# Gated windowed cross-attention followed by a routed expert-bias mixture

A Trainium2 kernel in raw Bass, and a series of changes to it. Each change is traced through the code, then its result is given.

The kernel walks the sequence in chunks of 512 columns, four chunks to a batch, and every engine runs its own `step(b, c, par)` over the same `walk`. In one step the tensor engine projects queries for the current chunk, scores it against its keys, finishes attention and the output projection for the chunk before, and projects values and keys for the chunk two ahead. The scalar engine copies and splits results out of PSUM, the vector engine does softmax reductions, transposes, residuals and router arithmetic, the gpsimd engine computes low parts, normalisation and inverse roots, and the sync engine moves data. A batch's router mixture is added later, for channel group 0 in chunk 3 of the next batch and for group 1 in chunk 0 of the batch after that. Only counting semaphores order the engines, and `done` and `final` turn a chunk and an index into the count to wait for.

## The kernel

This version passes the check below.

~~~python
from contextlib import ExitStack
import concourse.bass as bass
from concourse import mybir
F32 = mybir.dt.float32
F32R = mybir.dt.float32r
BF16 = mybir.dt.bfloat16
F16 = mybir.dt.float16
I32 = mybir.dt.int32
ALU = mybir.AluOpType
ACT = mybir.ActivationFunctionType
AX = mybir.AxisListType.X
P = 128
SUB = 32
HPG = 4
WINDOW = 16
LEFT = WINDOW // 2
KEYS = 48
CHUNK = 512
NB = CHUNK // SUB
HALF = NB // 2
UNITS = 4
EPS = 1e-5
NEG = -1e30
RSQRT_SEED = 0x5F3759DF
SCORE_SLOTS = 4
TOP = 2.0 ** 14
TINY = 1e-30
def gated_window_attention_and_router(nc, x, ctx, g_xattn, g_ffn, wqT, bq, wkT, bk, wvT, bv, woT, bo,
                                      wrT, rbias, experts, out):
    B, C, T = x.shape
    G = C // P
    NCH = T // CHUNK
    N = B * NCH
    E = wrT.shape[1]
    TB = CHUNK // P
    HD = C // 8
    SCALE = float(HD) ** -0.5
    assert HD == SUB and G == 2 and NCH == 4 and HPG * HD == P and B % 2 == 0
    with ExitStack() as stack:
        def sb(name, shape, dt=F32):
            return stack.enter_context(nc.sbuf_tensor(name, shape, dt))
        def bank(name):
            return stack.enter_context(nc.psum_tensor(name, [P, 512], F32))
        def sem(name):
            return stack.enter_context(nc.semaphore(name))
        x_in = sb("x_in", [P, G, T])
        x_hi = sb("x_hi", [P, G, CHUNK], F32R)
        x_lo = sb("x_lo", [P, G, CHUNK], F32R)
        c_in = sb("c_in", [P, G, CHUNK])
        c_hi = sb("c_hi", [P, G, CHUNK], F32R)
        c_lo = sb("c_lo", [P, G, CHUNK], F32R)
        x_res = sb("x_res", [P, G, CHUNK])
        wq_raw = sb("wq_raw", [P, G, C])
        w_hi = {k: sb(f"w{k}_hi", [P, G, C], F32R) for k in "qkvo"}
        w_lo = {k: sb(f"w{k}_lo", [P, G, C], F32R) for k in "qkvo"}
        bias = {k: sb(f"b{k}_col", [P, G]) for k in "qkvo"}
        keys = sb("keys", [P, G, LEFT + T + LEFT])
        values = sb("values", [P, G, LEFT + T + SUB - LEFT])
        q_diag = sb("q_diag", [P, G, NB, P])
        v_pair = sb("v_pair", [P, G, CHUNK + SUB])
        v_diag = sb("v_diag", [P, G, NB + 1, P])
        v_max = sb("v_max", [P, G, NCH])
        v_top = sb("v_top", [P, G])
        v_unscale = sb("v_unscale", [P, 2, G])
        v_scale = sb("v_scale", [P, G])
        score = sb("score", [P, SCORE_SLOTS, HALF, KEYS])
        prob = sb("prob", [P, 2, HALF, 2 * SUB])
        prob_t = sb("prob_t", [P, G, NB * 2 * SUB])
        att_hi = sb("att_hi", [P, G, CHUNK], F32R)
        att_lo = sb("att_lo", [P, G, CHUNK], F32R)
        x1 = [sb(f"x1_{i}", [P, G, T]) for i in range(2)]
        x1_t = sb("x1_t", [P, G, TB, P])
        ones = x1_t[:, 0, 0, :]
        wr = sb("wr", [P, T // P, E])
        ex = sb("ex", [E + 1, T])
        ident = sb("ident", [P, P])
        ident_b = sb("ident_b", [P, P], BF16)
        mask = sb("mask", [P, HALF, KEYS], BF16)
        wr_sum = sb("wr_sum", [P, E])
        rb = sb("rb", [P, E])
        gates = sb("gates", [P, 2])
        gate_a = sb("gate_a", [P, 1])
        gate_f = sb("gate_f", [P, 1])
        st_in = sb("st_in", [P, G, NCH, 6])
        st_x1 = sb("st_x1", [P, G, NCH, 6])
        mv_in = sb("mv_in", [P, G, 2])
        mv_x1 = sb("mv_x1", [P, G, 2])
        half_var = sb("half_var", [P, G])
        rs_in = sb("rs_in", [P, G])
        rs_x1 = sb("rs_x1", [P, G])
        nt = sb("nt", [P, G])
        pad = sb("pad", [P, 6])
        pool_pad = sb("pool_pad", [P, 1])
        neg_mean_in = sb("neg_mean_in", [P, G])
        neg_mean_x1 = sb("neg_mean_x1", [P, G])
        neg_max = sb("neg_max", [P, UNITS, HALF])
        p_sum = sb("p_sum", [P, UNITS, HALF])
        p_inv = sb("p_inv", [P, UNITS, HALF])
        lg = sb("lg", [P, G, 2, E])
        top = sb("top", [P, G, 8])
        neg_top = sb("neg_top", [P, G])
        z_all = sb("z_all", [P, G, 2])
        z_inv = sb("z_inv", [P, G])
        w_sum = sb("w_sum", [P, G])
        row_a = sb("row_a", [P, G])
        wd = sb("wd", [P, G, E + 1])
        wd_t = sb("wd_t", [E + 1, G, P])
        ps_s = [bank(f"ps_s{i}") for i in range(2)]
        ps_a = [bank(f"ps_a{i}") for i in range(G)]
        ps_j = [bank(f"ps_j{i}") for i in range(2)]
        ps_t = bank("ps_t")
        ps_r = bank("ps_r")
        ctx_in = sem("ctx_in")
        x_ld = [sem(f"x_ld{i}") for i in range(NCH)]
        res_in = sem("res_in")
        out_st = [sem(f"out_st{i}") for i in range(G)]
        w_ld = sem("w_ld")
        consts = sem("consts")
        zeros = sem("zeros")
        w_high = sem("w_high")
        w_low = sem("w_low")
        gate_rdy = sem("gate_rdy")
        sum_mm = sem("sum_mm")
        sum_rdy = sem("sum_rdy")
        av_mm = sem("av_mm")
        s_mm = sem("s_mm")
        o_mm = sem("o_mm")
        q_mm = sem("q_mm")
        v_mm = sem("v_mm")
        k_mm = sem("k_mm")
        t_mm = sem("t_mm")
        r_mm = sem("r_mm")
        wt_mm = sem("wt_mm")
        mix_mm = sem("mix_mm")
        xh_rdy = sem("xh_rdy")
        ch_rdy = sem("ch_rdy")
        xc_rdy = sem("xc_rdy")
        vh_rdy = sem("vh_rdy")
        ph_rdy = sem("ph_rdy")
        ah_rdy = sem("ah_rdy")
        e_rdy = sem("e_rdy")
        q_rdy = sem("q_rdy")
        v_rdy = sem("v_rdy")
        k_rdy = sem("k_rdy")
        xt_rdy = sem("xt_rdy")
        le_rdy = sem("le_rdy")
        wt_rdy = sem("wt_rdy")
        wqh_rdy = sem("wqh_rdy")
        xl_rdy = sem("xl_rdy")
        al_rdy = sem("al_rdy")
        vd_rdy = sem("vd_rdy")
        vm_rdy = sem("vm_rdy")
        vs_rdy = sem("vs_rdy")
        vl_rdy = sem("vl_rdy")
        mx_rdy = sem("mx_rdy")
        sh_rdy = sem("sh_rdy")
        su_rdy = sem("su_rdy")
        iv_rdy = sem("iv_rdy")
        pt_rdy = sem("pt_rdy")
        x1_rdy = sem("x1_rdy")
        st1_rdy = sem("st1_rdy")
        st2_rdy = sem("st2_rdy")
        ln1_rdy = sem("ln1_rdy")
        ln2_rdy = sem("ln2_rdy")
        small = sem("small")
        root1 = sem("root1")
        root2 = sem("root2")
        aggr1 = sem("aggr1")
        aggr2 = sem("aggr2")
        wsum_rdy = sem("wsum_rdy")
        lg_rdy = sem("lg_rdy")
        wd_rdy = sem("wd_rdy")
        wql_rdy = sem("wql_rdy")
        fin_rdy = sem("fin_rdy")
        cl_rdy = sem("cl_rdy")
        pm_rdy = sem("pm_rdy")
        pl_rdy = sem("pl_rdy")
        def done(per, b, c, off, i):
            return b * (per * NCH) + (per * (c + off) + i + 1)
        def live(b, c, off):
            return not isinstance(b, int) or 0 <= NCH * b + c + off < N
        def final(b, g, j):
            return (b + 1) * (NCH * G) + NCH * g + j + 1
        def finishing(b, c):
            if c == 3 and seq(b - 1):
                return 0, 1
            if c == 0 and seq(b - 2):
                return 1, 2
            return None
        def seq(b):
            return not isinstance(b, int) or 0 <= b < B
        def need(eng, s, value):
            if not isinstance(value, int) or value > 0:
                eng.wait_ge(s, value)
        def walk(eng, step):
            for c in (2, 3):
                step(-1, c, 1)
            for b in range(2):
                for c in range(NCH):
                    step(b, c, b % 2)
            with eng.Fori(2, B - 3, 2) as b:
                for c in range(NCH):
                    step(b, c, 0)
                for c in range(NCH):
                    step(b + 1, c, 1)
            for b in range(B - 2, B + 1):
                for c in range(NCH):
                    step(b, c, b % 2)
            step(B + 1, 0, 1 - B % 2)
        def place(c, off):
            return (c + off) % NCH, (c + off) // NCH
        def cols(ch):
            return slice(ch * CHUNK, (ch + 1) * CHUNK)
        def part(words, k):
            v = words.bitcast(F16)
            axes = " ".join(f"a{i}" for i in range(len(v.shape) - 1))
            return v.rearrange(f"{axes} (n k) -> {axes} n k", k=2)[..., k]
        block = stack.enter_context(nc.Block())
        @block.sync
        def _(sp):
            sp.dma_start(x_in[:, :, cols(0)], x[0, :, cols(0)].rearrange("(g p) t -> p g t", g=G)).then_inc(x_ld[0], 16)
            sp.dma_start(c_in[:], ctx[0, :, cols(0)].rearrange("(g p) t -> p g t", g=G)).then_inc(ctx_in, 16)
            for ch in range(1, NCH):
                sp.dma_start(x_in[:, :, cols(ch)],
                             x[0, :, cols(ch)].rearrange("(g p) t -> p g t", g=G)).then_inc(x_ld[ch], 16)
            sp.dma_start(wq_raw[:], wqT.rearrange("(g p) o -> p g o", g=G)).then_inc(w_ld, 16)
            for i, w in enumerate((wkT, wvT, woT)):
                sp.dma_start(x1[1][:, :, i * C:(i + 1) * C], w.rearrange("(g p) o -> p g o", g=G)).then_inc(w_ld, 16)
            for k, v in zip("qkvo", (bq, bk, bv, bo)):
                sp.dma_start(bias[k][:], v).then_inc(w_ld, 16)
            sp.dma_start(gates[:, 0:1], g_xattn.partition_broadcast(P)).then_inc(w_ld, 16)
            sp.dma_start(gates[:, 1:2], g_ffn.partition_broadcast(P)).then_inc(w_ld, 16)
            sp.dma_start(rb[:], rbias.partition_broadcast(P)).then_inc(w_ld, 16)
            sp.dma_start(wr[:], wrT.rearrange("(n p) e -> p n e", p=P)).then_inc(w_ld, 16)
            sp.dma_start(ex[0:E, :], experts).then_inc(w_ld, 16)
            def address(ap):
                if not isinstance(ap.offset, int):
                    sp.to_reg(ap.offset * 4)
                return ap
            def step(b, c, par):
                if live(b, c, 0):
                    rows_in = address(x[b, :, cols(c)].rearrange("(g p) t -> p g t", g=G))
                    need(sp, x1_rdy, done(2, b, c, -1, 1))
                    sp.dma_start(x_res[:], rows_in).then_inc(res_in, 16)
                if finishing(b, c):
                    g, back = finishing(b, c)
                    rows_out = address(out[b - back, g * P:(g + 1) * P, :])
                    need(sp, fin_rdy, final(b - back, g, NCH - 1))
                    sp.dma_start(rows_out, x1[par if back == 2 else 1 - par][:, g, :]).then_inc(out_st[g], 16)
                if live(b, c, 3) and live(b, c, 2):
                    ch, db = place(c, 3)
                    rows_in = address(ctx[b + db, :, cols(ch)].rearrange("(g p) t -> p g t", g=G))
                    need(sp, cl_rdy, done(1, b, c, 2, 0))
                    sp.dma_start(c_in[:], rows_in).then_inc(ctx_in, 16)
                if live(b, c, 5) and live(b, c, 1):
                    ch, db = place(c, 5)
                    rows_in = address(x[b + db, :, cols(ch)].rearrange("(g p) t -> p g t", g=G))
                    need(sp, xl_rdy, done(1, b, c, 1, 0))
                    sp.dma_start(x_in[:, :, cols(ch)], rows_in).then_inc(x_ld[ch], 16)
            walk(sp, step)
            for g in range(G):
                sp.wait_ge(out_st[g], 16 * (B + 1))
            sp.wait_ge(w_ld, 16 * 13)
        @block.gpsimd
        def _(pool):
            pool.memset(keys[:], 0.0).then_inc(zeros, 1)
            pool.memset(values[:], 0.0).then_inc(zeros, 1)
            pool.memset(ident[:], 0.0).then_inc(consts, 1)
            pool.memset(ident_b[:], 0.0).then_inc(consts, 1)
            pool.memset(mask[:], 0.0).then_inc(consts, 1)
            pool.wait_ge(consts, 3)
            pool.affine_select(out=ident[:], in_=ident[:], compare_op=ALU.not_equal, fill=1.0, base=0,
                               pattern=[[-1, P]], channel_multiplier=1).then_inc(consts, 1)
            pool.affine_select(out=ident_b[:], in_=ident_b[:], compare_op=ALU.not_equal, fill=1.0, base=0,
                               pattern=[[-1, P]], channel_multiplier=1).then_inc(consts, 1)
            pool.wait_ge(consts, 5)
            for h in range(HPG):
                m = mask[SUB * h:SUB * (h + 1)]
                pool.affine_select(out=m, in_=m, compare_op=ALU.is_ge, fill=NEG, base=0,
                                   pattern=[[0, HALF], [1, KEYS]], channel_multiplier=-1).then_inc(consts, 1)
                pool.wait_ge(consts, 6 + 2 * h)
                pool.affine_select(out=m, in_=m, compare_op=ALU.is_ge, fill=NEG, base=WINDOW - 1,
                                   pattern=[[0, HALF], [-1, KEYS]], channel_multiplier=1).then_inc(consts, 1)
                pool.wait_ge(consts, 7 + 2 * h)
            pool.memset(ones, 1.0).then_inc(consts, 1)
            pool.memset(q_diag[:], 0.0).then_inc(zeros, 1)
            pool.memset(v_diag[:], 0.0).then_inc(zeros, 1)
            pool.memset(prob[:], 0.0).then_inc(zeros, 1)
            pool.wait_ge(zeros, 5)
            pool.memset(ex[E:E + 1, :], 1.0).then_inc(consts, 1)
            pool.wait_ge(consts, 15)
            NEWTON = 15
            def inverse_root(chain, base, mv, rs, neg_mean, ready):
                k = [0]
                def link(ins):
                    k[0] += 1
                    ins.then_inc(chain, 1)
                    pool.wait_ge(chain, base + k[0])
                    pool.tensor_tensor(pool_pad[:], ident[:, 0:1], ident[:, 0:1], ALU.mult)
                link(pool.tensor_scalar(half_var[:], mv[:, :, 1], EPS, None, ALU.add))
                link(pool.tensor_scalar(rs[:].bitcast(I32), half_var[:].bitcast(I32), -0.5, float(RSQRT_SEED),
                                       ALU.mult, ALU.add))
                link(pool.tensor_scalar(half_var[:], half_var[:], -0.5, None, ALU.mult))
                for _ in range(3):
                    link(pool.tensor_tensor(nt[:], rs[:], rs[:], ALU.mult))
                    link(pool.tensor_tensor(nt[:], nt[:], half_var[:], ALU.mult))
                    link(pool.tensor_scalar(nt[:], nt[:], 1.5, None, ALU.add))
                    link(pool.tensor_tensor(rs[:], rs[:], nt[:], ALU.mult))
                assert k[0] == NEWTON
                pool.tensor_scalar(neg_mean[:], mv[:, :, 0], -1.0, None, ALU.mult).then_inc(ready, 1)
            def ln1(b):
                need(pool, aggr1, (b + 1) * (G + 1))
                pool.tensor_tensor(pool_pad[:], ident[:, 0:1], ident[:, 0:1], ALU.mult)
                inverse_root(root1, b * NEWTON, mv_in, rs_in, neg_mean_in, ln1_rdy)
            ln1(0)
            def step(b, c, par):
                if c == 3 and seq(b + 1) and live(b, c, 0):
                    ln1(b + 1)
                def x_low():
                    ch, _ = place(c, 1)
                    need(pool, xh_rdy, done(1, b, c, 1, 0))
                    pool.tensor_tensor(x_lo[:], x_in[:, :, cols(ch)], x_hi[:], ALU.subtract).then_inc(xl_rdy, 1)
                if live(b, c, 1) and c < 3:
                    x_low()
                if live(b, c, 2):
                    need(pool, ch_rdy, done(1, b, c, 2, 0))
                    pool.tensor_tensor(c_lo[:], c_in[:], c_hi[:], ALU.subtract).then_inc(cl_rdy, 1)
                if live(b, c, 1) and c == 3:
                    x_low()
                def normalise(u):
                    need(pool, iv_rdy, done(UNITS, b, c, 0, u))
                    pool.tensor_tensor(score[:, u], score[:, u],
                                       p_inv[:, u, :].unsqueeze(2).to_broadcast([P, HALF, KEYS]),
                                       ALU.mult).then_inc(pm_rdy, 1)
                def low(u):
                    need(pool, ph_rdy, done(UNITS, b, c, 0, u))
                    pool.tensor_tensor(part(prob[:, u % 2], 1)[:, :, 0:KEYS], score[:, u],
                                       part(prob[:, u % 2], 0)[:, :, 0:KEYS], ALU.subtract).then_inc(pl_rdy, 1)
                if live(b, c, 0):
                    normalise(0)
                    normalise(1)
                    low(0)
                    low(1)
                    normalise(2)
                    normalise(3)
                    low(2)
                    low(3)
                if c == 0 and seq(b - 1):
                    need(pool, aggr2, b * (G + 1))
                    pool.tensor_tensor(pool_pad[:], ident[:, 0:1], ident[:, 0:1], ALU.mult)
                    inverse_root(root2, (b - 1) * NEWTON, mv_x1, rs_x1, neg_mean_x1, ln2_rdy)
            walk(pool, step)
        @block.scalar
        def _(act):
            act.wait_ge(w_ld, 16 * 13)
            act.activation(gate_a[:], gates[:, 0:1], ACT.Tanh).then_inc(gate_rdy, 1)
            act.activation(gate_f[:], gates[:, 1:2], ACT.Tanh).then_inc(gate_rdy, 1)
            act.wait_ge(gate_rdy, 3)
            for i, k in enumerate("kvo"):
                act.activation(w_hi[k][:], x1[1][:, :, i * C:(i + 1) * C], ACT.Copy,
                               ).then_inc(w_high, 1)
            act.wait_ge(zeros, 5)
            def step(b, c, par):
                def attention_high(g):
                    need(act, av_mm, done(2, b, c, -1, g))
                    need(act, o_mm, done(2, b, c, -2, 1))
                    need(act, al_rdy, done(2, b, c, -2, g))
                    act.activation(att_hi[:, g], ps_a[g][:], ACT.Copy,
                                   scale=v_unscale[:, (c - 1) % 2, g:g + 1]).then_inc(ah_rdy, 1)
                def spread_queries(g):
                    need(act, q_mm, done(2, b, c, 0, g))
                    need(act, s_mm, done(UNITS, b, c, -1, UNITS - 1))
                    for h in range(HPG):
                        r = slice(SUB * h, SUB * (h + 1))
                        act.activation(q_diag[r, g, :, r], ps_s[g][r, :].rearrange("p (n i) -> p n i", i=SUB),
                                       ACT.Identity, bias=bias["q"][r, g:g + 1]).then_inc(q_rdy, 1)
                if live(b, c, 0):
                    spread_queries(0)
                if live(b, c, -1):
                    attention_high(0)
                if live(b, c, 0):
                    for g in range(G):
                        if g == 0:
                            need(act, vs_rdy, done(3, b, c, 0, 2))
                        act.activation(part(v_pair[:, g], 0), values[:, g, c * CHUNK:(c + 1) * CHUNK + SUB],
                                       ACT.Copy, scale=v_scale[:, g:g + 1]).then_inc(vh_rdy, 1)
                if live(b, c, -1):
                    attention_high(1)
                if live(b, c, 0):
                    spread_queries(1)
                def centre():
                    ch, db = place(c, 1)
                    need(act, x_ld[ch], (b + db + 1) * 16)
                    need(act, ln1_rdy, b + db + 1)
                    for g in range(G):
                        act.activation(x_in[:, g, cols(ch)], x_in[:, g, cols(ch)], ACT.Identity,
                                       bias=neg_mean_in[:, g:g + 1]).then_inc(xc_rdy, 1)
                def x_high():
                    ch, _ = place(c, 1)
                    need(act, xc_rdy, done(2, b, c, 1, 1))
                    need(act, q_mm, done(2, b, c, 0, 1))
                    act.activation(x_hi[:], x_in[:, :, cols(ch)], ACT.Copy).then_inc(xh_rdy, 1)
                if live(b, c, 1) and c < 3:
                    centre()
                if live(b, c, 1) and c < 3:
                    x_high()
                if live(b, c, 2):
                    need(act, ctx_in, done(1, b, c, 2, 0) * 16)
                    need(act, k_mm, done(2, b, c, 1, 1))
                    need(act, cl_rdy, done(1, b, c, 1, 0))
                    act.activation(c_hi[:], c_in[:], ACT.Copy).then_inc(ch_rdy, 1)
                if live(b, c, 1) and c == 3:
                    centre()
                    x_high()
                def exponent(u):
                    need(act, sh_rdy, done(UNITS, b, c, 0, u))
                    act.activation(score[:, u], score[:, u], ACT.Exp, scale=SCALE).then_inc(e_rdy, 1)
                def high(u):
                    need(act, pm_rdy, done(UNITS, b, c, 0, u))
                    need(act, pt_rdy, done(UNITS, b, c, 0, u - 2))
                    act.activation(part(prob[:, u % 2], 0)[:, :, 0:KEYS], score[:, u], ACT.Copy).then_inc(ph_rdy, 1)
                if live(b, c, 0):
                    exponent(0)
                    exponent(1)
                if c == 2 and seq(b - 1):
                    need(act, wt_mm, b)
                    act.activation(wd_t[:], ps_t[0:E + 1, 0:G * P].rearrange("e (g p) -> e g p", g=G),
                                   ACT.Copy).then_inc(wt_rdy, 1)
                def copy_rows(g):
                    need(act, t_mm, done(2, b, c, -1, g))
                    need(act, r_mm, done(1, b, c, -2, 0))
                    act.activation(x1_t[:, g], ps_t[:].rearrange("p (k t) -> p k t", k=TB), ACT.Copy).then_inc(xt_rdy, 1)
                ch, _ = place(c, 2)
                at = slice(LEFT + ch * CHUNK, LEFT + (ch + 1) * CHUNK)
                def copy_values(g):
                    need(act, v_mm, done(2, b, c, 2, g))
                    need(act, vl_rdy, done(2, b, c, -1, 1))
                    act.activation(values[:, g, at], ps_j[g][:], ACT.Identity,
                                   bias=bias["v"][:, g:g + 1]).then_inc(v_rdy, 1)
                def copy_keys(g):
                    need(act, k_mm, done(2, b, c, 2, g))
                    need(act, s_mm, done(UNITS, b, c, -1, UNITS - 1))
                    act.activation(keys[:, g, at], ps_j[g][:], ACT.Identity,
                                   bias=bias["k"][:, g:g + 1]).then_inc(k_rdy, 1)
                if live(b, c, 0):
                    exponent(2)
                    high(0)
                if live(b, c, -1):
                    copy_rows(0)
                if live(b, c, 2):
                    copy_values(0)
                if live(b, c, 0):
                    exponent(3)
                    high(1)
                if live(b, c, 2):
                    copy_values(1)
                if c == 1 and seq(b - 1):
                    need(act, lg_rdy, b * G)
                    for g in range(G):
                        for j in range(2):
                            act.activation(lg[:, g, j], lg[:, g, j], ACT.Exp, bias=neg_top[:, g:g + 1],
                                           accum_out=z_all[:, g, j:j + 1]).then_inc(le_rdy, 1)
                if c == 3 and seq(b + 1):
                    need(act, ln1_rdy, b + 2)
                    need(act, q_mm, done(2, b, c, 0, 1))
                    for g in range(G):
                        act.activation(w_hi["q"][:, g], wq_raw[:, g], ACT.Copy, scale=rs_in[:, g:g + 1]).then_inc(wqh_rdy, 1)
                if live(b, c, -1):
                    copy_rows(1)
                if live(b, c, 2):
                    copy_keys(0)
                if live(b, c, 0):
                    high(2)
                if live(b, c, 2):
                    copy_keys(1)
                if live(b, c, 0):
                    high(3)
            walk(act, step)
        @block.vector
        def _(dve):
            dve.wait_ge(gate_rdy, 2)
            dve.wait_ge(w_ld, 16 * 13)
            wo_staged = x1[1][:, :, 2 * C:3 * C]
            dve.tensor_scalar(wo_staged, wo_staged, gate_a[:], None, ALU.mult).then_inc(gate_rdy, 1)
            dve.tensor_scalar(bias["o"][:], bias["o"][:], gate_a[:], None, ALU.mult).then_inc(sum_rdy, 1)
            for i, k in enumerate("kvo"):
                dve.wait_ge(w_high, i + 1)
                dve.tensor_tensor(w_lo[k][:], x1[1][:, :, i * C:(i + 1) * C], w_hi[k][:], ALU.subtract).then_inc(w_low, 1)
            dve.wait_ge(sum_mm, 1)
            dve.tensor_copy(wr_sum[:], ps_r[:, 0:E]).then_inc(sum_rdy, 1)
            dve.memset(pad[:, 3:4], 0.0).then_inc(fin_rdy, NCH * G)
            for g in range(G):
                dve.memset(pad[:, 4 + g:5 + g], 0.0).then_inc(out_st[g], 16)
            dve.wait_ge(sum_rdy, 2)
            dve.wait_ge(zeros, 5)
            def stats_in(ch):
                for g in range(G):
                    dve.bn_stats(st_in[:, g, ch], x_in[:, g, cols(ch)]).then_inc(st1_rdy, 1)
            def aggregate_in(b):
                need(dve, st1_rdy, b * (NCH * G) + NCH * G)
                dve.memset(pad[:, 1:2], 0.0).then_inc(aggr1, 1)
                for g in range(G):
                    dve.bn_aggr(mv_in[:, g], st_in[:, g]).then_inc(aggr1, 1)
            for ch in range(NCH):
                dve.wait_ge(x_ld[ch], 16)
                stats_in(ch)
            aggregate_in(0)
            ROUTER = 12
            def step(b, c, par):
                def attention_low(g):
                    need(dve, ah_rdy, done(2, b, c, -1, g))
                    dve.scalar_tensor_tensor(att_lo[:, g], ps_a[g][:], v_unscale[:, (c - 1) % 2, g:g + 1],
                                             att_hi[:, g], ALU.mult, ALU.subtract).then_inc(al_rdy, 1)
                def spread(g):
                    need(dve, vh_rdy, done(2, b, c, 0, g))
                    dve.scalar_tensor_tensor(part(v_pair[:, g], 1), values[:, g, c * CHUNK:(c + 1) * CHUNK + SUB],
                                             v_scale[:, g:g + 1], part(v_pair[:, g], 0),
                                             ALU.mult, ALU.subtract).then_inc(vl_rdy, 1)
                    need(dve, vl_rdy, done(2, b, c, 0, g))
                    need(dve, av_mm, done(2, b, c, -1, g))
                    for h in range(HPG):
                        r = slice(SUB * h, SUB * (h + 1))
                        dve.transpose(v_diag[r, g, :, r],
                                      v_pair[r, g].rearrange("p (n i) -> p n i", i=SUB)).then_inc(vd_rdy, 1)
                def shift(u):
                    s = ps_s[u % 2][:, 0:HALF * KEYS].rearrange("p (n k) -> p n k", k=KEYS)
                    need(dve, s_mm, done(UNITS, b, c, 0, u))
                    dve.tensor_reduce(neg_max[:, u], s, AX, ALU.max, negate=True).then_inc(mx_rdy, 1)
                    need(dve, mx_rdy, done(UNITS, b, c, 0, u))
                    need(dve, pl_rdy, done(UNITS, b, c, 0, u - SCORE_SLOTS))
                    dve.tensor_tensor(score[:, u], s, neg_max[:, u, :].unsqueeze(2).to_broadcast([P, HALF, KEYS]),
                                      ALU.add).then_inc(sh_rdy, 1)
                def invert(u):
                    need(dve, e_rdy, done(UNITS, b, c, 0, u))
                    dve.tensor_reduce(p_sum[:, u], score[:, u], AX, ALU.add).then_inc(su_rdy, 1)
                    need(dve, su_rdy, done(UNITS, b, c, 0, u))
                    dve.reciprocal(p_inv[:, u], p_sum[:, u]).then_inc(iv_rdy, 1)
                def turn(u):
                    need(dve, pl_rdy, done(UNITS, b, c, 0, u))
                    need(dve, av_mm, done(2, b, c, -1, u // 2))
                    dve.transpose(prob_t[:, u // 2, (u % 2) * CHUNK:(u % 2 + 1) * CHUNK],
                                  prob[:, u % 2].rearrange("p n k -> p (n k)")).then_inc(pt_rdy, 1)
                def residual(g):
                    ch, db = place(c, -1)
                    buf = x1[(par if db == 0 else 1 - par)]
                    need(dve, o_mm, done(2, b, c, -1, g))
                    need(dve, res_in, done(1, b, c, -1, 0) * 16)
                    if ch == 0:
                        need(dve, out_st[g], b * 16)
                    dve.scalar_tensor_tensor(buf[:, g, cols(ch)], ps_j[g][:], bias["o"][:, g:g + 1], x_res[:, g],
                                             ALU.add, ALU.add).then_inc(x1_rdy, 1)
                def stats_x1(g):
                    ch, db = place(c, -1)
                    buf = x1[(par if db == 0 else 1 - par)]
                    need(dve, x1_rdy, done(2, b, c, -1, g))
                    dve.bn_stats(st_x1[:, g, ch], buf[:, g, cols(ch)]).then_inc(st2_rdy, 1)
                def finish(g, back, j):
                    buf = x1[par if back == 2 else 1 - par]
                    need(dve, mix_mm, (b - back) * (NCH * G) + NCH * g + j + 1)
                    dve.scalar_tensor_tensor(buf[:, g, cols(j)], buf[:, g, cols(j)], row_a[:, g:g + 1],
                                             ps_j[j % 2][:], ALU.mult, ALU.add).then_inc(fin_rdy, 1)
                if live(b, c, -1):
                    attention_low(0)
                if finishing(b, c):
                    for j in (0, 1):
                        finish(*finishing(b, c), j)
                if live(b, c, 0):
                    shift(0)
                if live(b, c, 4) and live(b, c, 0):
                    ch, db = place(c, 4)
                    need(dve, x_ld[ch], (b + db + 1) * 16)
                    stats_in(ch)
                    if c == 3:
                        aggregate_in(b + 1)
                if live(b, c, -1):
                    attention_low(1)
                if finishing(b, c):
                    for j in (2, 3):
                        finish(*finishing(b, c), j)
                if live(b, c, 0):
                    spread(0)
                if live(b, c, -1):
                    residual(0)
                if live(b, c, 0):
                    shift(1)
                if live(b, c, -1):
                    residual(1)
                    stats_x1(0)
                    stats_x1(1)
                if c == 0 and seq(b - 1):
                    need(dve, st2_rdy, b * (NCH * G))
                    dve.memset(pad[:, 2:3], 0.0).then_inc(aggr2, 1)
                    for g in range(G):
                        dve.bn_aggr(mv_x1[:, g], st_x1[:, g]).then_inc(aggr2, 1)
                if live(b, c, 0):
                    invert(0)
                    shift(2)
                    invert(1)
                if c == 1 and seq(b - 1):
                    router_logits(b)
                if live(b, c, 0):
                    shift(3)
                    invert(2)
                    invert(3)
                    turn(0)
                    turn(1)
                    spread(1)
                if c == 3 and seq(b + 1):
                    need(dve, wqh_rdy, (b + 2) * G)
                    for g in range(G):
                        dve.scalar_tensor_tensor(w_lo["q"][:, g], wq_raw[:, g], rs_in[:, g:g + 1], w_hi["q"][:, g],
                                                 ALU.mult, ALU.subtract).then_inc(wql_rdy, 1)
                if live(b, c, 2):
                    ch, _ = place(c, 2)
                    need(dve, v_rdy, done(2, b, c, 2, 1))
                    dve.tensor_reduce(v_max[:, :, ch], values[:, :, LEFT + ch * CHUNK:LEFT + (ch + 1) * CHUNK],
                                      AX, ALU.max, apply_absolute_value=True).then_inc(vm_rdy, 1)
                if live(b, c, 1):
                    ch, _ = place(c, 1)
                    first, last = max(ch - 1, 0), min(ch + 1, NCH - 1)
                    slot = v_unscale[:, ch % 2]
                    need(dve, vm_rdy, done(1, b, c, 2 if live(b, c, 2) else 1, 0))
                    dve.tensor_reduce(v_top[:], v_max[:, :, first:last + 1], AX, ALU.max).then_inc(vs_rdy, 1)
                    need(dve, vs_rdy, done(3, b, c, 1, 0))
                    dve.tensor_scalar(slot, v_top[:], TINY, 1.0 / TOP, ALU.max, ALU.mult).then_inc(vs_rdy, 1)
                    need(dve, vs_rdy, done(3, b, c, 1, 1))
                    dve.reciprocal(v_scale[:], slot).then_inc(vs_rdy, 1)
                if c == 1 and seq(b - 1):
                    router_weights(b)
                if live(b, c, 0):
                    turn(2)
                    turn(3)
            def router_logits(b):
                base = (b - 1) * ROUTER
                need(dve, r_mm, (b - 1) * NCH + NCH)
                need(dve, ln2_rdy, b)
                for g in range(G):
                    dve.scalar_tensor_tensor(wd[:, g, 0:E], wr_sum[:], neg_mean_x1[:, g:g + 1], ps_r[:, g * E:(g + 1) * E],
                                             ALU.mult, ALU.add).then_inc(small, 1)
                dve.wait_ge(small, base + 2)
                for g in range(G):
                    dve.scalar_tensor_tensor(lg[:, g, 0], wd[:, g, 0:E], rs_x1[:, g:g + 1], rb[:],
                                             ALU.mult, ALU.add).then_inc(small, 1)
                dve.wait_ge(small, base + 4)
                dve.memset(pad[:, 0:1], 0.0).then_inc(small, 1)
                for g in range(G):
                    dve.max(top[:, g], lg[:, g, 0]).then_inc(small, 1)
                dve.wait_ge(small, base + 7)
                dve.tensor_scalar(neg_top[:], top[:, :, 0], -1.0, None, ALU.mult).then_inc(small, 1)
                dve.match_replace(lg[:, 0, 1], top[:, 0], lg[:, 0, 0], NEG).then_inc(lg_rdy, 1)
                dve.match_replace(lg[:, 1, 1], top[:, 1], lg[:, 1, 0], NEG).then_inc(lg_rdy, 1)
            def router_weights(b):
                base = (b - 1) * ROUTER
                need(dve, le_rdy, b * (2 * G))
                need(dve, lg_rdy, b * G)
                dve.reciprocal(z_inv[:], z_all[:, :, 0]).then_inc(small, 1)
                dve.tensor_tensor(wd[:, :, 0:E], lg[:, :, 0], lg[:, :, 1], ALU.subtract).then_inc(small, 1)
                dve.wait_ge(small, base + 10)
                dve.tensor_scalar(z_inv[:], z_inv[:], gate_f[:], None, ALU.mult).then_inc(small, 1)
                dve.wait_ge(small, base + 11)
                dve.tensor_tensor(wd[:, :, 0:E], wd[:, :, 0:E], z_inv[:].unsqueeze(2).to_broadcast([P, G, E]),
                                  ALU.mult).then_inc(small, 1)
                dve.wait_ge(small, base + 12)
                dve.tensor_reduce(w_sum[:], wd[:, :, 0:E], AX, ALU.add).then_inc(wsum_rdy, 1)
                need(dve, wsum_rdy, 3 * b - 2)
                dve.tensor_tensor(w_sum[:], w_sum[:], rs_x1[:], ALU.mult).then_inc(wsum_rdy, 1)
                need(dve, wsum_rdy, 3 * b - 1)
                dve.tensor_scalar(row_a[:], w_sum[:], 1.0, None, ALU.add).then_inc(wsum_rdy, 1)
                dve.tensor_tensor(wd[:, :, E:E + 1].rearrange("p g o -> p (g o)"), w_sum[:], neg_mean_x1[:],
                                  ALU.mult).then_inc(wd_rdy, 1)
            walk(dve, step)
        @block.tensor
        def _(pe):
            pe.wait_ge(w_ld, 16 * 13)
            pe.wait_ge(consts, 15)
            for i in range(T // P):
                ins = pe.matmul(ps_r[:, 0:E], ones, wr[:, i], start=(i == 0), stop=(i == T // P - 1))
            ins.then_inc(sum_mm, 1)
            pe.wait_ge(w_low, 3)
            def project(dst, k, g, hi, lo):
                o = slice(g * P, (g + 1) * P)
                terms = [(w_hi[k], hi), (w_lo[k], hi), (w_hi[k], lo)]
                n = 0
                for w, v in terms:
                    for i in range(G):
                        ins = pe.matmul(dst[:], w[:, i, o], v[:, i], start=(n == 0), stop=(n == 2 * G + 1))
                        n += 1
                return ins
            def step(b, c, par):
                def mixture(g, back, j):
                    need(pe, wt_rdy, b - back + 1)
                    if j < 2 and live(b, c, 1):
                        need(pe, k_rdy, done(2, b, c, 1, j))
                    elif j < 2 and live(b, c, -2):
                        need(pe, x1_rdy, done(2, b, c, -2, j))
                    elif j < 2:
                        need(pe, x1_rdy, 2 * N)
                        need(pe, fin_rdy, final(B - 1, g - 1, 2 + j))
                    else:
                        need(pe, fin_rdy, final(b - back, g, j - 2))
                    pe.matmul(ps_j[j % 2][:], wd_t[:, g], ex[:, cols(j)], start=True, stop=True).then_inc(mix_mm, 1)
                if live(b, c, 0):
                    for g in range(G):
                        need(pe, xl_rdy, done(1, b, c, 0, 0))
                        need(pe, wql_rdy, (b + 1) * G)
                        need(pe, sh_rdy, done(UNITS, b, c, -1, 2 + g))
                        project(ps_s[g], "q", g, x_hi, x_lo).then_inc(q_mm, 1)
                def scores(u):
                    g, half = u // 2, u % 2
                    if u < 2:
                        need(pe, q_rdy, done(8, b, c, 0, 4 * u + 3))
                    else:
                        need(pe, sh_rdy, done(UNITS, b, c, 0, u - 2))
                    s = ps_s[u % 2]
                    pe.matmul(s[:, 0:HALF * KEYS], ident_b[:], mask[:].rearrange("p n k -> p (n k)"),
                              start=True, stop=False)
                    for n in range(HALF):
                        tb = half * HALF + n
                        at = c * CHUNK + tb * SUB
                        ins = pe.matmul(s[:, n * KEYS:(n + 1) * KEYS], q_diag[:, g, tb], keys[:, g, at:at + KEYS],
                                        start=False, stop=(n == HALF - 1))
                    ins.then_inc(s_mm, 1)
                def attend(g):
                    need(pe, pt_rdy, done(UNITS, b, c, -1, 2 * g + 1))
                    need(pe, vd_rdy, done(8, b, c, -1, 4 * g + 3))
                    need(pe, al_rdy, done(2, b, c, -2, g))
                    for j in range(NB + 1):
                        lo = max(0, (2 * j - 1) * SUB)
                        hi = min(2 * NB * SUB, (2 * j + 1) * SUB)
                        q0 = max(0, (j - 1) * SUB)
                        q1 = min(CHUNK, (j + 1) * SUB)
                        for n, (kv, kp) in enumerate(((0, 0), (1, 0), (0, 1))):
                            ins = pe.matmul(ps_a[g][:, q0:q1], part(v_diag[:, g, j], kv),
                                            part(prob_t[:, g, lo:hi], kp),
                                            start=(j == 0 and n == 0), stop=(j == NB), skip_group_check=True)
                    ins.then_inc(av_mm, 1)
                if finishing(b, c):
                    for j in (0, 1):
                        mixture(*finishing(b, c), j)
                if live(b, c, -1):
                    attend(0)
                if live(b, c, 0):
                    need(pe, k_rdy, done(2, b, c, 1 if live(b, c, 1) else 0, 1))
                    scores(0)
                if live(b, c, -1):
                    attend(1)
                if finishing(b, c):
                    for j in (2, 3):
                        mixture(*finishing(b, c), j)
                if live(b, c, -1):
                    for g in range(G):
                        if g == 0:
                            need(pe, al_rdy, done(2, b, c, -1, 1))
                        if live(b, c, 1):
                            need(pe, k_rdy, done(2, b, c, 1, g))
                        if c == 3 and seq(b - 1):
                            need(pe, fin_rdy, final(b - 1, 0, 2 + g))
                        if c == 0 and seq(b - 2):
                            need(pe, fin_rdy, final(b - 2, 1, 2 + g))
                        project(ps_j[g], "o", g, att_hi, att_lo).then_inc(o_mm, 1)
                if live(b, c, 0):
                    scores(1)
                if c == 2 and seq(b - 1):
                    need(pe, wd_rdy, b)
                    need(pe, xt_rdy, done(2, b, c, -2, 1) if live(b, c, -2) else 2 * N)
                    for g in range(G):
                        ins = pe.transpose(ps_t[0:E + 1, g * P:(g + 1) * P], wd[:, g], ident[:])
                    ins.then_inc(wt_mm, 1)
                def rows(g):
                    ch, db = place(c, -1)
                    buf = x1[(par if db == 0 else 1 - par)]
                    need(pe, x1_rdy, done(2, b, c, -1, g))
                    need(pe, xt_rdy, done(2, b, c, -1, g - 1))
                    if c == 2 and seq(b - 1):
                        need(pe, wt_rdy, b)
                    for k in range(TB):
                        t = ch * CHUNK + k * P
                        ins = pe.transpose(ps_t[:, k * P:(k + 1) * P], buf[:, g, t:t + P], ident[:])
                    ins.then_inc(t_mm, 1)
                if live(b, c, 0):
                    scores(2)
                if live(b, c, -1):
                    rows(0)
                if live(b, c, 0):
                    scores(3)
                if live(b, c, 2):
                    for g in range(G):
                        need(pe, cl_rdy, done(1, b, c, 2, 0))
                        if live(b, c, -1):
                            need(pe, x1_rdy, done(2, b, c, -1, g))
                        else:
                            need(pe, k_rdy, done(2, b, c, 1, g))
                        project(ps_j[g], "v", g, c_hi, c_lo).then_inc(v_mm, 1)
                if live(b, c, -1):
                    rows(1)
                if live(b, c, 2):
                    for g in range(G):
                        need(pe, v_rdy, done(2, b, c, 2, g))
                        project(ps_j[g], "k", g, c_hi, c_lo).then_inc(k_mm, 1)
                if live(b, c, -1):
                    ch, db = place(c, -1)
                    need(pe, xt_rdy, done(2, b, c, -1, 1))
                    if ch == 0:
                        need(pe, lg_rdy, b * G)
                        if isinstance(b, int) and b == 0:
                            need(pe, sum_rdy, 2)
                    for k in range(TB):
                        for g in range(G):
                            ins = pe.matmul(ps_r[:, g * E:(g + 1) * E], x1_t[:, g, k], wr[:, ch * TB + k],
                                            start=(ch == 0 and k == 0 and g == 0),
                                            stop=(ch == NCH - 1 and k == TB - 1), skip_group_check=True)
                    ins.then_inc(r_mm, 1)
            walk(pe, step)
def kernel(**inputs):
    import numpy as np
    import concourse.bacc as bacc
    from concourse import mybir as _mybir
    from concourse.bass_utils import run_bass_kernel_spmd as run
    a = {k: np.asarray(v) for k, v in inputs.items()}
    col = lambda v: np.ascontiguousarray(v.reshape(2, 128).T)
    arrays = {
        "x_dram": a["x"], "ctx_dram": a["ctx_4096"], "g_xattn_dram": a["g_xattn"], "g_ffn_dram": a["g_ffn"],
        "wqT_dram": a["L0_xattn_Wq"].T, "bq_dram": col(a["L0_xattn_bq"]),
        "wkT_dram": a["L0_xattn_Wk"].T, "bk_dram": col(a["L0_xattn_bk"]),
        "wvT_dram": a["L0_xattn_Wv"].T, "bv_dram": col(a["L0_xattn_bv"]),
        "woT_dram": a["L0_xattn_Wo"].T, "bo_dram": col(a["L0_xattn_bo"]),
        "wrT_dram": a["L0_ffn_router_weight"].T, "rbias_dram": a["L0_ffn_router_bias"],
        "experts_dram": a["L0_ffn_expert_bias"],
    }
    arrays = {k: np.ascontiguousarray(v) for k, v in arrays.items()}
    nc = bacc.Bacc("TRN2", target_bir_lowering=False, num_devices=1)
    args = [nc.dram_tensor(k, v.shape, _mybir.dt.from_np(v.dtype), kind="ExternalInput").ap() for k, v in arrays.items()]
    args.append(nc.dram_tensor("out_dram", a["x"].shape, _mybir.dt.float32, kind="ExternalOutput").ap())
    gated_window_attention_and_router(nc, *args)
    r = run(nc, [arrays], core_ids=[0])
    return r.results[0]["out_dram"]
~~~

## The check

Each version is built for the chip and then run in the instruction-level simulator with its race detector on. The run must end, and the outputs must be finite and agree with the reference within bounds. A version can fail by a data race (a PSUM bank conflict among them), a semaphore race, a deadlock, NaN or inf, wrong values, a read of memory that it has not written, or a refusal by the build. The simulator fills memory that was never written with NaN and refuses most reads of bytes that still belong to an earlier tile.

## Change 1, to the kernel above

~~~diff
--- before.py
+++ after.py
@@ -695,7 +695,6 @@
                         need(pe, x1_rdy, done(2, b, c, -2, j))
                     elif j < 2:
                         need(pe, x1_rdy, 2 * N)
-                        need(pe, fin_rdy, final(B - 1, g - 1, 2 + j))
                     else:
                         need(pe, fin_rdy, final(b - back, g, j - 2))
                     pe.matmul(ps_j[j % 2][:], wd_t[:, g], ex[:, cols(j)], start=True, stop=True).then_inc(mix_mm, 1)
~~~

The change removes, from the last `j < 2` branch of `mixture`, the wait on `fin_rdy`, leaving `x1_rdy` at `2 * N` as that branch's wait on `ps_j`. Two things are to be checked: whether at `step(B + 1, 0)` `finish` has read `ps_j[j]` for group 0 before `mixture` overwrites it, and whether at `step(B, 3)` `x1_rdy` covers every earlier read of `ps_j`.

At `step(B + 1, 0)`, `live` is false for offsets 1 and -2, so `mixture(1, 2, j)` with `j` below 2 takes the last branch. Its waits are `wt_rdy` at `B` and `x1_rdy` at `2 * N`, both already met in `step(B, 3)`. There the tensor engine issued four blocks of group 0. The one for `j` 2, into `ps_j[0]`, waited for `finish` at `j` 0, and `j` 3 waited for `j` 1. No wait covers `finish` at `j` 2 or 3. The increment of `mix_mm` releases the reader and does not hold the writer, so group 1's `j` 0 block can enter `ps_j[0]` before `finish(0, 1, 2)` has read it.

At `step(B, 3)`, the last readers of `ps_j` are the two `residual` calls of `step(B, 0)`, whose second raises `x1_rdy` to `2 * N`. The projection they read had itself waited for `final(b - 2, 1, 2 + g)`. That place holds.

The Trainium skill's page "PSUM — Partial Sum Buffer" states that two engines on one bank and quadrant collide without arbitration. The unordered pair on `ps_j[0]` is a data race.

Verdict: it fails with a data race.

Result: the version failed with a data race.

~~~text
PsumBankConflict: PSUM bank conflict (core 0): DVE READ(ps_j0) and the earlier PE WRITE(ps_j0) both use PSUM bank 4, partitions 0-31, and nothing orders them: the earlier instruction is PE instruction #13101 and engine DVE is only synchronized with PE instructions through #13099. Two engines may not access one 2048-byte PSUM bank within the same 32-partition quadrant at the same time, reads included and whether or not their bytes overlap (here partitions 0-127 on PE and 0-127 on DVE): the bank is one single-ported RAM per partition and the hardware does not arbitrate. On trn2 the NEFF runs to completion and NRT reports TRAINIUM_NC_ERROR_TYPE_PSUM_COLLISION (NRT_EXEC_COMPLETED_WITH_ERR, code 1004), a colliding read can return corrupted data and a colliding Activation or DVE write is mostly dropped; measured for every pairing of a PE write, an Activation read or write and a DVE read or write in one block, clean across quadrants and across banks. Order the two with a semaphore wait, or put them on different banks. (neuron-cc's scheduler fences such pairs, in a pass concourse does not run; Tile serializes the accesses to each PSUM bank.)
[cut]
~~~

## Change 2, to the kernel above

~~~diff
--- before.py
+++ after.py
@@ -743,11 +743,6 @@
                     need(pe, k_rdy, done(2, b, c, 1 if live(b, c, 1) else 0, 1))
                     scores(0)
                 if live(b, c, -1):
-                    attend(1)
-                if finishing(b, c):
-                    for j in (2, 3):
-                        mixture(*finishing(b, c), j)
-                if live(b, c, -1):
                     for g in range(G):
                         if g == 0:
                             need(pe, al_rdy, done(2, b, c, -1, 1))
@@ -810,6 +805,9 @@
                                             start=(ch == 0 and k == 0 and g == 0),
                                             stop=(ch == NCH - 1 and k == TB - 1), skip_group_check=True)
                     ins.then_inc(r_mm, 1)
+                if c >= 2 and seq(b - 1):
+                    for j in (0, 1):
+                        mixture(c - 2, 1, j)
             walk(pe, step)
 def kernel(**inputs):
     import numpy as np
~~~

On the tensor engine the change takes out `attend(1)` and the `mixture` calls for `j` 2 and 3, and adds `mixture(c - 2, 1, j)` for `j` 0 and 1 at the end of `step`. Two things are to be checked: whether `av_mm` reaches every count `attention_high` waits for with `ps_a[1]` written, and whether the `mix_mm` increments match, in number and order, what `finish` expects.

`attention_high(g)` waits for `av_mm` at `done(2, b, c, -1, g)`, which is 1 and 2 at `step(0, 1)`. The tensor engine now calls only `attend(0)`, so this step gives one increment and nothing writes `ps_a[1]`. The scalar engine stops in `attention_high(1)` at `av_mm` 2, leaving `ah_rdy` at 1. The vector engine stops in `attention_low(1)` at `ah_rdy` 2, leaving `al_rdy` at 1. The tensor engine stops before `project(ps_j[g], "o", g, att_hi, att_lo)` at `al_rdy` 2. The next `av_mm` increment is `attend(0)` of `step(0, 2)`, behind that wait, so the circle is closed.

For batch 0, `mix_mm` still gets eight increments. Their order is group 0 with `j` 0 and 1 in `step(1, 2)`, the same two blocks in `step(1, 3)`, then group 1 with `j` 0 and 1 twice. The third increment is the product with `cols(0)`, where `finish` at `j` 2 expects `cols(2)`, which is never multiplied. This second fault starts at `step(1, 2)`, after every engine has already stopped.

Verdict: it deadlocks.

Result: the version deadlocked.

~~~text
DeadlockException: Deadlock detected!
simulate(): machine quiescent with 20 timeline(s) still parked — deadlock:
  core 0 I-1815: parked on SemWait { wait: SyncWait { sync_type: semaphore, id: 116, ant_name: Some("av_mm"), wait_mode: sem_ge_imm, wait_value: Some(2), wait_reg: None }, receive_overhead_ns: 8 }
  core 0 I-1817: parked on DeviceAcquire { device: Engine { engine: Activation, component: WAIT_STAGE }, role: OTHER, parts: DeviceParts { mask: 65535, mode: 0 } }
  core 0 I-3839: parked on SemWait { wait: SyncWait { sync_type: semaphore, id: 131, ant_name: Some("ah_rdy"), wait_mode: sem_ge_imm, wait_value: Some(2), wait_reg: None }, receive_overhead_ns: 7 }
  core 0 I-3841: parked on DeviceAcquire { device: Engine { engine: DVE, component: WAIT_STAGE }, role: OTHER, parts: DeviceParts { mask: 65535, mode: 0 } }
[cut]
~~~

## Change 3, to the kernel above

~~~diff
--- before.py
+++ after.py
@@ -689,13 +689,10 @@
             def step(b, c, par):
                 def mixture(g, back, j):
                     need(pe, wt_rdy, b - back + 1)
-                    if j < 2 and live(b, c, 1):
-                        need(pe, k_rdy, done(2, b, c, 1, j))
-                    elif j < 2 and live(b, c, -2):
-                        need(pe, x1_rdy, done(2, b, c, -2, j))
-                    elif j < 2:
-                        need(pe, x1_rdy, 2 * N)
-                        need(pe, fin_rdy, final(B - 1, g - 1, 2 + j))
+                    if j < 2 and live(b, c, 2):
+                        need(pe, k_rdy, done(2, b, c, 2, j))
+                    elif j < 2 and live(b, c, -1):
+                        need(pe, x1_rdy, done(2, b, c, -1, j))
                     else:
                         need(pe, fin_rdy, final(b - back, g, j - 2))
                     pe.matmul(ps_j[j % 2][:], wd_t[:, g], ex[:, cols(j)], start=True, stop=True).then_inc(mix_mm, 1)
@@ -705,6 +702,24 @@
                         need(pe, wql_rdy, (b + 1) * G)
                         need(pe, sh_rdy, done(UNITS, b, c, -1, 2 + g))
                         project(ps_s[g], "q", g, x_hi, x_lo).then_inc(q_mm, 1)
+                if live(b, c, -1):
+                    for g in range(G):
+                        need(pe, pt_rdy, done(UNITS, b, c, -1, 2 * g + 1))
+                        need(pe, vd_rdy, done(8, b, c, -1, 4 * g + 3))
+                        need(pe, al_rdy, done(2, b, c, -2, g))
+                        for j in range(NB + 1):
+                            lo = max(0, (2 * j - 1) * SUB)
+                            hi = min(2 * NB * SUB, (2 * j + 1) * SUB)
+                            q0 = max(0, (j - 1) * SUB)
+                            q1 = min(CHUNK, (j + 1) * SUB)
+                            for n, (kv, kp) in enumerate(((0, 0), (1, 0), (0, 1))):
+                                ins = pe.matmul(ps_a[g][:, q0:q1], part(v_diag[:, g, j], kv),
+                                                part(prob_t[:, g, lo:hi], kp),
+                                                start=(j == 0 and n == 0), stop=(j == NB), skip_group_check=True)
+                        ins.then_inc(av_mm, 1)
+                if finishing(b, c):
+                    for j in (2, 3):
+                        mixture(*finishing(b, c), j)
                 def scores(u):
                     g, half = u // 2, u % 2
                     if u < 2:
~~~

The change makes `mixture` wait on `k_rdy` or `x1_rdy` one chunk later, and inserts inline attention matmuls for both groups and `mixture` calls for `j` 2 and 3 before `scores`. Two things are to be checked: whether the `k_rdy` value is reachable from work issued before `mixture`, and whether `av_mm` and `mix_mm` rise once per result their waiters count.

`finishing` first returns a pair at `step(1, 3)`. There `done(2, 1, 3, 2, 0)` is 19, while `copy_keys` has given 18 counts for the nine chunks before. The nineteenth needs the `"k"` projection of that same step, which stands behind `mixture` on the tensor engine. The inserted call for `j` 2 stops even sooner, at `fin_rdy` 9, since `finish` at `j` 0 needs a `mixture` that comes later. The value is unreachable, but only from `step(1, 3)` on.

At `step(0, 1)` the inserted loop writes both `ps_a` banks and raises `av_mm` to 2. The old `attend(0)` and `attend(1)` remain and would raise it to 4, against two counts per chunk in `attention_high`. `mix_mm` likewise rises twice for `j` 2 and 3.

At `av_mm` 1 the scalar engine reads `ps_a[0]` in `attention_high(0)`. The kept `attend(0)` waits for `pt_rdy` 2 and `vd_rdy` 4, both already met, and its `al_rdy` value is -1, which `need` skips. It therefore rewrites `ps_a[0]` with no order against that read, two engines on one bank, long before `step(1, 3)`.

Verdict: it fails with a data race.

Result: the version failed with a data race.

~~~text
PsumBankConflict: PSUM bank conflict (core 0): PE WRITE(ps_a0) and the earlier Activation READ(ps_a0) both use PSUM bank 2, partitions 0-31, and nothing orders them: the earlier instruction is Activation instruction #51 and engine PE is only synchronized with Activation instructions through #46. Two engines may not access one 2048-byte PSUM bank within the same 32-partition quadrant at the same time, reads included and whether or not their bytes overlap (here partitions 0-127 on Activation and 0-127 on PE): the bank is one single-ported RAM per partition and the hardware does not arbitrate. On trn2 the NEFF runs to completion and NRT reports TRAINIUM_NC_ERROR_TYPE_PSUM_COLLISION (NRT_EXEC_COMPLETED_WITH_ERR, code 1004), a colliding read can return corrupted data and a colliding Activation or DVE write is mostly dropped; measured for every pairing of a PE write, an Activation read or write and a DVE read or write in one block, clean across quadrants and across banks. Order the two with a semaphore wait, or put them on different banks. (neuron-cc's scheduler fences such pairs, in a pass concourse does not run; Tile serializes the accesses to each PSUM bank.)
[cut]
~~~

## Change 4, to the kernel above

~~~diff
--- before.py
+++ after.py
@@ -377,15 +377,18 @@
                 if live(b, c, 0):
                     spread_queries(0)
                 if live(b, c, -1):
-                    attention_high(0)
+                    for g in range(G):
+                        need(act, av_mm, done(2, b, c, -1, g))
+                        need(act, o_mm, done(2, b, c, -2, 1))
+                        need(act, al_rdy, done(2, b, c, -2, g))
+                        act.activation(att_hi[:, g], ps_a[g][:], ACT.Copy,
+                                       scale=v_unscale[:, (c - 1) % 2, g:g + 1]).then_inc(ah_rdy, 1)
                 if live(b, c, 0):
                     for g in range(G):
                         if g == 0:
                             need(act, vs_rdy, done(3, b, c, 0, 2))
                         act.activation(part(v_pair[:, g], 0), values[:, g, c * CHUNK:(c + 1) * CHUNK + SUB],
                                        ACT.Copy, scale=v_scale[:, g:g + 1]).then_inc(vh_rdy, 1)
-                if live(b, c, -1):
-                    attention_high(1)
                 if live(b, c, 0):
                     spread_queries(1)
                 def centre():
~~~

On the scalar engine the change issues both groups' `att_hi` activations together, so group 1's now precedes the `v_pair` activations instead of following them. Two things are to be checked: whether `av_mm` for group 1 can be reached without the `vh_rdy` and `q_rdy` increments that come later, and whether `ah_rdy` still counts the groups in the order `attention_low` and `al_rdy` assume.

Group 1's wait is `av_mm` at `done(2, b, c, -1, 1)`, raised by `attend(1)`. That call waits for `pt_rdy`, `vd_rdy` and `al_rdy` counts of chunks c - 1 and c - 2. Ahead of it on the tensor engine stands `scores(0)`, which needs `q_rdy` at `done(8, b, c, 0, 3)`. Those four increments come from `spread_queries(0)`, still in front of the new loop. The four from `spread_queries(1)` are first needed by `scores(1)`, which stands behind `attend(1)`, and this chunk's `vh_rdy` by `spread` on the vector engine. Neither is needed to reach `attend(1)`, so no circle closes.

The loop runs `g` 0 and then 1, with one `ah_rdy` increment each, so the counts 2(c - 1) + 1 and 2(c - 1) + 2 within a batch still name groups 0 and 1 for `attention_low`. Each activation keeps its `o_mm` and `al_rdy` waits before overwriting `att_hi[:, g]`.

The scale `v_unscale[:, (c - 1) % 2]` was already awaited through `vs_rdy` when the scalar engine handled `v_pair` in the step before. Its slot is rewritten only after `attention_low(1)` has waited for `ah_rdy`. Every buffer keeps its order.

Verdict: it passes the check.

Result: the version passed the check.

## Change 5, to the kernel above

~~~diff
--- before.py
+++ after.py
@@ -560,24 +560,15 @@
                     dve.scalar_tensor_tensor(buf[:, g, cols(j)], buf[:, g, cols(j)], row_a[:, g:g + 1],
                                              ps_j[j % 2][:], ALU.mult, ALU.add).then_inc(fin_rdy, 1)
                 if live(b, c, -1):
-                    attention_low(0)
-                if finishing(b, c):
-                    for j in (0, 1):
-                        finish(*finishing(b, c), j)
-                if live(b, c, 0):
-                    shift(0)
-                if live(b, c, 4) and live(b, c, 0):
-                    ch, db = place(c, 4)
-                    need(dve, x_ld[ch], (b + db + 1) * 16)
-                    stats_in(ch)
-                    if c == 3:
-                        aggregate_in(b + 1)
-                if live(b, c, -1):
-                    attention_low(1)
+                    for g in range(G):
+                        need(dve, ah_rdy, done(2, b, c, -1, g))
+                        dve.scalar_tensor_tensor(att_lo[:, g], ps_a[g][:], v_unscale[:, (c - 1) % 2, g:g + 1],
+                                                 att_hi[:, g], ALU.mult, ALU.subtract).then_inc(al_rdy, 1)
                 if finishing(b, c):
                     for j in (2, 3):
                         finish(*finishing(b, c), j)
                 if live(b, c, 0):
+                    shift(0)
                     spread(0)
                 if live(b, c, -1):
                     residual(0)
~~~

On the vector engine the change computes both groups of `att_lo` together at the start of `step`, moves `shift(0)` after `finish`, and drops the `finish` calls for `j` 0 and 1 and the in-step `stats_in` and `aggregate_in`. Two things are to be checked: whether `aggr1` reaches the count each `ln1` waits for, and whether `fin_rdy` reaches every count `mixture` and the output DMA wait for.

`aggregate_in(0)`, called before the walk, makes one `memset` and two `bn_aggr` increments, so `aggr1` stands at 3. In the changed `step` no line calls `aggregate_in` or `stats_in`. At `step(0, 3)` the gpsimd engine enters `ln1(1)`, which waits for `aggr1` at (1 + 1) * 3 = 6. Nothing raises it, so `ln1_rdy` stays at 1.

The scalar engine reaches `centre()` in `step(0, 3)` and waits for `ln1_rdy` 2. `exponent(0)` stands behind it, so `e_rdy` stays at 12. The vector engine then stops in `invert(0)` at `e_rdy` 13, and the others run dry behind these three. Putting both `att_lo` groups before `shift(0)` does not stop anything sooner, because `scores(0)` and `attend(1)` wait for no `sh_rdy` of the current chunk.

`fin_rdy` starts at 8. At `step(1, 3)`, `mixture` for `j` 2 waits for 9, which `finish` at `j` 0 would give, while `finish` at `j` 2 waits for `mix_mm` 3 with 2 raised. The output DMA wants 12. This second deadlock lies beyond `step(0, 3)`, where progress has already ended.

Verdict: it deadlocks.

Result: the version deadlocked.

~~~text
DeadlockException: Deadlock detected!
simulate(): machine quiescent with 22 timeline(s) still parked — deadlock:
  core 0 I-1970: parked on SemWait { wait: SyncWait { sync_type: semaphore, id: 154, ant_name: Some("ln1_rdy"), wait_mode: sem_ge_imm, wait_value: Some(2), wait_reg: None }, receive_overhead_ns: 8 }
  core 0 I-1971: parked on DeviceAcquire { device: Engine { engine: Activation, component: WAIT_STAGE }, role: OTHER, parts: DeviceParts { mask: 65535, mode: 0 } }
  core 0 I-1973: parked on DeviceAcquire { device: Engine { engine: Activation, component: WAIT_STAGE }, role: OTHER, parts: DeviceParts { mask: 65535, mode: 0 } }
  core 0 I-4030: parked on SemWait { wait: SyncWait { sync_type: semaphore, id: 132, ant_name: Some("e_rdy"), wait_mode: sem_ge_imm, wait_value: Some(13), wait_reg: None }, receive_overhead_ns: 7 }
[cut]
~~~

## Change 6, to the kernel above

~~~diff
--- before.py
+++ after.py
@@ -602,9 +602,9 @@
                     shift(3)
                     invert(2)
                     invert(3)
+                    spread(1)
                     turn(0)
                     turn(1)
-                    spread(1)
                 if c == 3 and seq(b + 1):
                     need(dve, wqh_rdy, (b + 2) * G)
                     for g in range(G):
@@ -630,6 +630,15 @@
                 if live(b, c, 0):
                     turn(2)
                     turn(3)
+                if live(b, c, 5) and live(b, c, 1):
+                    ch, db = place(c, 5)
+                    need(dve, x_ld[ch], (b + db + 1) * 16)
+                    stats_in(ch)
+                    if ch == NCH - 1:
+                        aggregate_in(b + db)
+                if c >= 2 and seq(b - 1):
+                    for j in (0, 1):
+                        finish(c - 2, 1, j)
             def router_logits(b):
                 base = (b - 1) * ROUTER
                 need(dve, r_mm, (b - 1) * NCH + NCH)
~~~

On the vector engine the change moves `spread(1)` ahead of `turn(0)` and `turn(1)`, and appends to `step` a `stats_in` for the chunk five ahead and `finish(c - 2, 1, j)` for `j` 0 and 1. Two things are to be checked: whether each block of `x1` is finished exactly once, after its own `mixture`, and whether `st1_rdy` and `aggr1` advance once per chunk and batch.

The old `finish` calls for all four `j` remain at chunks 3 and 0. The appended calls run for `j` 0 and 1 with group 0 at c = 2 and group 1 at c = 3. Each waits for its own `mix_mm` count, which `mixture` raises in the step after, but blocks 0 and 1 are scaled and added to twice. That begins at `step(1, 2)`.

The four-ahead `stats_in` also remains, so a chunk is counted twice. `st1_rdy` starts at 8, becomes 10 in `step(-1, 3)`, 14 after `step(0, 0)`, 18 after `step(0, 1)`, and 20 with the old call of `step(0, 2)`. The appended call there writes `st_in[:, g, 3]`, taking it to 22, and calls `aggregate_in(1)`, which waits only for 16. That count was met in `step(0, 1)`, so `bn_aggr` reads `st_in` with nothing ordering it after the last `bn_stats`.

The Trainium skill's page "VectorE: DVE Perf Modes" says a same-engine read-after-write needs a semaphore. It also measured one intervening op removing the stale read, and the `pad` memset stands between, so the broken thing here is the check's ordering rule. The read is a data race, met before `step(1, 2)`.

Verdict: it fails with a data race.

Result: the version failed with a data race.

~~~text
RaceCondition: Single-core race (core 0)
READ(st_in) without proper synchronization with prior op WRITE(st_in) which is DVE instruction #154, but this READ is only synchronized with DVE instructions through #150.
Prior Instruction I-4016 : DVE BNStats wait:S[x_ld3]>=32 out=[dt.float32@st_in_set+18:[[48, 128], [1, 6]]] in=[dt.float32@x_in_set+1536:[[4096, 128], [1, 512]]]  update:S[st1_rdy]++1
Current Instruction I-4020 : DVE BNStatsAggregate out=[dt.float32@mv_in_set:[[4, 128], [1, 2]]] in=[dt.float32@st_in_set:[[48, 128], [1, 24]]]  update:S[aggr1]++1
~~~

## Change 7, on top of change 4

~~~diff
--- before.py
+++ after.py
@@ -361,12 +361,6 @@
                                ).then_inc(w_high, 1)
             act.wait_ge(zeros, 5)
             def step(b, c, par):
-                def attention_high(g):
-                    need(act, av_mm, done(2, b, c, -1, g))
-                    need(act, o_mm, done(2, b, c, -2, 1))
-                    need(act, al_rdy, done(2, b, c, -2, g))
-                    act.activation(att_hi[:, g], ps_a[g][:], ACT.Copy,
-                                   scale=v_unscale[:, (c - 1) % 2, g:g + 1]).then_inc(ah_rdy, 1)
                 def spread_queries(g):
                     need(act, q_mm, done(2, b, c, 0, g))
                     need(act, s_mm, done(UNITS, b, c, -1, UNITS - 1))
@@ -470,14 +464,14 @@
                         act.activation(w_hi["q"][:, g], wq_raw[:, g], ACT.Copy, scale=rs_in[:, g:g + 1]).then_inc(wqh_rdy, 1)
                 if live(b, c, -1):
                     copy_rows(1)
+                if live(b, c, 0):
+                    high(2)
                 if live(b, c, 2):
                     copy_keys(0)
                 if live(b, c, 0):
-                    high(2)
+                    high(3)
                 if live(b, c, 2):
                     copy_keys(1)
-                if live(b, c, 0):
-                    high(3)
             walk(act, step)
         @block.vector
         def _(dve):
@@ -510,10 +504,6 @@
             aggregate_in(0)
             ROUTER = 12
             def step(b, c, par):
-                def attention_low(g):
-                    need(dve, ah_rdy, done(2, b, c, -1, g))
-                    dve.scalar_tensor_tensor(att_lo[:, g], ps_a[g][:], v_unscale[:, (c - 1) % 2, g:g + 1],
-                                             att_hi[:, g], ALU.mult, ALU.subtract).then_inc(al_rdy, 1)
                 def spread(g):
                     need(dve, vh_rdy, done(2, b, c, 0, g))
                     dve.scalar_tensor_tensor(part(v_pair[:, g], 1), values[:, g, c * CHUNK:(c + 1) * CHUNK + SUB],
@@ -563,24 +553,15 @@
                     dve.scalar_tensor_tensor(buf[:, g, cols(j)], buf[:, g, cols(j)], row_a[:, g:g + 1],
                                              ps_j[j % 2][:], ALU.mult, ALU.add).then_inc(fin_rdy, 1)
                 if live(b, c, -1):
-                    attention_low(0)
-                if finishing(b, c):
-                    for j in (0, 1):
-                        finish(*finishing(b, c), j)
-                if live(b, c, 0):
-                    shift(0)
-                if live(b, c, 4) and live(b, c, 0):
-                    ch, db = place(c, 4)
-                    need(dve, x_ld[ch], (b + db + 1) * 16)
-                    stats_in(ch)
-                    if c == 3:
-                        aggregate_in(b + 1)
-                if live(b, c, -1):
-                    attention_low(1)
+                    for g in range(G):
+                        need(dve, ah_rdy, done(2, b, c, -1, g))
+                        dve.scalar_tensor_tensor(att_lo[:, g], ps_a[g][:], v_unscale[:, (c - 1) % 2, g:g + 1],
+                                                 att_hi[:, g], ALU.mult, ALU.subtract).then_inc(al_rdy, 1)
                 if finishing(b, c):
                     for j in (2, 3):
                         finish(*finishing(b, c), j)
                 if live(b, c, 0):
+                    shift(0)
                     spread(0)
                 if live(b, c, -1):
                     residual(0)
@@ -605,9 +586,9 @@
                     shift(3)
                     invert(2)
                     invert(3)
+                    spread(1)
                     turn(0)
                     turn(1)
-                    spread(1)
                 if c == 3 and seq(b + 1):
                     need(dve, wqh_rdy, (b + 2) * G)
                     for g in range(G):
@@ -633,6 +614,15 @@
                 if live(b, c, 0):
                     turn(2)
                     turn(3)
+                if live(b, c, 5) and live(b, c, 1):
+                    ch, db = place(c, 5)
+                    need(dve, x_ld[ch], (b + db + 1) * 16)
+                    stats_in(ch)
+                    if ch == NCH - 1:
+                        aggregate_in(b + db)
+                if c >= 2 and seq(b - 1):
+                    for j in (0, 1):
+                        finish(c - 2, 1, j)
             def router_logits(b):
                 base = (b - 1) * ROUTER
                 need(dve, r_mm, (b - 1) * NCH + NCH)
@@ -723,33 +713,9 @@
                         ins = pe.matmul(s[:, n * KEYS:(n + 1) * KEYS], q_diag[:, g, tb], keys[:, g, at:at + KEYS],
                                         start=False, stop=(n == HALF - 1))
                     ins.then_inc(s_mm, 1)
-                def attend(g):
-                    need(pe, pt_rdy, done(UNITS, b, c, -1, 2 * g + 1))
-                    need(pe, vd_rdy, done(8, b, c, -1, 4 * g + 3))
-                    need(pe, al_rdy, done(2, b, c, -2, g))
-                    for j in range(NB + 1):
-                        lo = max(0, (2 * j - 1) * SUB)
-                        hi = min(2 * NB * SUB, (2 * j + 1) * SUB)
-                        q0 = max(0, (j - 1) * SUB)
-                        q1 = min(CHUNK, (j + 1) * SUB)
-                        for n, (kv, kp) in enumerate(((0, 0), (1, 0), (0, 1))):
-                            ins = pe.matmul(ps_a[g][:, q0:q1], part(v_diag[:, g, j], kv),
-                                            part(prob_t[:, g, lo:hi], kp),
-                                            start=(j == 0 and n == 0), stop=(j == NB), skip_group_check=True)
-                    ins.then_inc(av_mm, 1)
-                if finishing(b, c):
-                    for j in (0, 1):
-                        mixture(*finishing(b, c), j)
-                if live(b, c, -1):
-                    attend(0)
                 if live(b, c, 0):
                     need(pe, k_rdy, done(2, b, c, 1 if live(b, c, 1) else 0, 1))
                     scores(0)
-                if live(b, c, -1):
-                    attend(1)
-                if finishing(b, c):
-                    for j in (2, 3):
-                        mixture(*finishing(b, c), j)
                 if live(b, c, -1):
                     for g in range(G):
                         if g == 0:
@@ -813,6 +779,9 @@
                                             start=(ch == 0 and k == 0 and g == 0),
                                             stop=(ch == NCH - 1 and k == TB - 1), skip_group_check=True)
                     ins.then_inc(r_mm, 1)
+                if c >= 2 and seq(b - 1):
+                    for j in (0, 1):
+                        mixture(c - 2, 1, j)
             walk(pe, step)
 def kernel(**inputs):
     import numpy as np
~~~

The change reorders `high` and `copy_keys`, groups the `att_lo` work, moves `spread(1)`, `stats_in` and the `j` 0 and 1 `finish` and `mixture` calls, and deletes `attend` and the other `mixture` calls. Two things are to be checked: whether `ps_a` is written and `av_mm` raised for every chunk, and whether `mix_mm` reaches each count `finish` waits for at `j` 2 and 3.

In `step(0, 1)` the scalar engine's loop waits for `av_mm` at `done(2, 0, 1, -1, 0)` = 1 before it reads `ps_a[0]`. The diff deletes `attend`, the only place in the version it starts from that writes `ps_a` and raises `av_mm`, and its added lines do neither. In `step(0, 0)` the `av_mm` values of `spread` and `turn` are 0 or below, so `need` skips them and that step completes.

At `step(0, 1)` the scalar engine therefore stops at `av_mm` 1 with `ah_rdy` at 0. The vector engine stops at `ah_rdy` 1 in its new `att_lo` loop, so `al_rdy` stays at 0. The tensor engine stops before the `"o"` projection at `al_rdy` 2. The gpsimd engine stops in `x_low` at `xh_rdy` 3, since `x_high` stands behind the scalar engine's wait.

`mix_mm` has its own circle, later. It is 2 after `step(1, 2)`. In `step(1, 3)`, `finish(0, 1, 2)` waits for 3, but the next `mixture` follows the `"o"` projection, which waits for `fin_rdy` 11 from that same `finish`. Only four increments exist per batch where eight are counted. The missing `av_mm` halts everything first.

Verdict: it deadlocks.

Result: the version deadlocked.

~~~text
DeadlockException: Deadlock detected!
simulate(): machine quiescent with 24 timeline(s) still parked — deadlock:
  core 0 I-1810: parked on SemWait { wait: SyncWait { sync_type: semaphore, id: 116, ant_name: Some("av_mm"), wait_mode: sem_ge_imm, wait_value: Some(1), wait_reg: None }, receive_overhead_ns: 8 }
  core 0 I-1812: parked on DeviceAcquire { device: Engine { engine: Activation, component: WAIT_STAGE }, role: OTHER, parts: DeviceParts { mask: 65535, mode: 0 } }
  core 0 I-1814: parked on DeviceAcquire { device: Engine { engine: Activation, component: WAIT_STAGE }, role: OTHER, parts: DeviceParts { mask: 65535, mode: 0 } }
  core 0 I-1815: parked on DeviceAcquire { device: Engine { engine: Activation, component: WAIT_STAGE }, role: OTHER, parts: DeviceParts { mask: 65535, mode: 0 } }
[cut]
~~~
